# A change to a kernel

A Trainium2 kernel in raw Bass. Each change is traced through the code before it is run; then its result is given, and at the end why.

## The inputs

From the reference program:

~~~python
kernel_name = 'mk_gnn_resnorm_d2_gnn_r8_48f0ff'
~~~

The reference program's inputs, by name, type and shape:

~~~text
x: float32 [6250, 128]
src: int32 [206250]
dst: int32 [206250]
edge_attr_64: float32 [206250, 64]
L0_gnn_W_pre: float32 [320, 128]
L0_gnn_b_pre: float32 [128]
L0_gnn_W_post1: float32 [1664, 128]
L0_gnn_b_post1: float32 [128]
L0_gnn_W_post2: float32 [128, 128]
L0_gnn_b_post2: float32 [128]
L1_gnn_gcn_w: float32 [128, 128]
L1_gnn_gcn_b: float32 [128]
L1_gnn_gat_w: float32 [128, 256]
L1_gnn_att_src: float32 [2, 128]
L1_gnn_att_dst: float32 [2, 128]
L1_gnn_gat_b: float32 [128]
L1_gnn_ln_gamma: float32 [128]
L1_gnn_ln_beta: float32 [128]
~~~

## The kernel

This version passes the check below. Parts that the changes do not touch are left out, as marked.

~~~python
from contextlib import ExitStack
import concourse.bass as bass
from concourse import mybir
F32 = mybir.dt.float32
BF16 = mybir.dt.bfloat16
F16 = mybir.dt.float16
I32 = mybir.dt.int32
ALU = mybir.AluOpType
ACT = mybir.ActivationFunctionType
ds = bass.ds
N = 6250
E = 206250
NP = 6400
NB = NP // 128
CH = 512
NPR = (E + 2 * CH - 1) // (2 * CH)
NCH = 2 * NPR
EP = NCH * CH
COLS = EP // 128
W = 32
WB0 = 64
TMAX = 816
TJ = (TMAX + 127) // 128
TP = TJ * 128
TK = 2 * TMAX + 24
TLESS = 64
BIG = 1.0e30
# ... lines 28 to 32 left out
NW = ND * DW
# ... lines 34 to 41 left out
class Entry:
    def __init__(self, i, o):
        self.i, self.o = i, o
    def at(self, n=0):
        return self.i + (self.o + n)
    def slot(self, m):
        return self.o % m
    def uses(self, m, n=0):
        return (self.i + (self.o + m * (1 + n))) // m
    def first(self, m):
        return isinstance(self.i, int) and self.i + self.o < m
def pipeline(eng, T, U, D, stages):
    for i in range(D):
        for lag, f in stages:
            if i >= lag:
                f(Entry(i // U * U, i % U - lag))
    with eng.bass.Fori(D, T, U, engines=bass.OrderedEngineSet([eng.engine])) as i:
        for k in range(U):
            for lag, f in stages:
                f(Entry(i, k - lag))
    for k in range(D):
        for lag, f in stages:
            if k < lag:
                f(Entry(T, k - lag))
class Chain:
    def __init__(self, eng, sem):
        self.eng, self.sem, self.n = eng, sem, 0
# ... lines 69 to 76 left out
def build(nc, d, out, upto=99):
    with ExitStack() as top:
        def sem(name):
            return top.enter_context(nc.semaphore(name))
        def sbt(stack, name, shape, dt=F32):
            return stack.enter_context(nc.sbuf_tensor(name, shape, dt))
        def pst(stack, name, shape, dt=F32):
            return stack.enter_context(nc.psum_tensor(name, shape, dt))
# ... lines 85 to 94 left out
        XS = dram("XS", [NP, 128])
        RPD = dram("RPD", [NP])
        VL = dram("VL", [EP + 384, 2])
        WTD = dram("WTD", [2, NR * 128])
        TAB = dram("TAB", [NP, 130])
        ADT = dram("ADT", [NP, 2])
        DQ = dram("DQ", [3, NP])
        DEG = dram("DEG", [NP])
        acc = sbt(top, "acc", [128, 5, NP])
        baseF = sbt(top, "baseF", [128, TMAX + 16])
        tb = sbt(top, "tb", [128, 4 * CH], I32)
        ident = sbt(top, "ident", [128, 128])
        iotaW = sbt(top, "iotaW", [128, WB0])
        nid = sbt(top, "nid", [128, 1])
        ones = sbt(top, "ones", [128, 128])
# ... lines 110 to 112 left out
        s_sync = sem("s_sync")
        s_pad = sem("s_pad")
        l_gw = sem("l_gw")
        with ExitStack() as ph:
# ... lines 117 to 132 left out
            rowi = hl[0:1, :, 0:NCH + 1]
# ... lines 134 to 180 left out
            def _(e):
                e.memset(ident[:, :], 0.0).then_inc(p_c, 1)
                e.wait_ge(p_c, 1)
                e.affine_select(out=ident[:, :], in_=ident[:, :], compare_op=ALU.not_equal, fill=1.0,
                                base=0, pattern=[[-1, 128]], channel_multiplier=1).then_inc(p_c, 1)
                e.memset(ones[:, :], 1.0).then_inc(p_c, 1)
# ... lines 187 to 195 left out
                e.iota(odd[:, :], pattern=[[0, 1]], base=0, channel_multiplier=1).then_inc(p_c, 1)
                e.memset(bpre[:, :], 0.0).then_inc(p_c, 1)
                e.memset(vp[:, :], -1.0).then_inc(p_c, 1)
                e.memset(acc[:, 1:3, :], 0.0).then_inc(p_z, 1)
# ... lines 200 to 207 left out
                e.dma_start(tb[0:1, 0:2 * TMAX].rearrange("a (k n) -> a k n", k=2), TBI.rearrange("(a k n) -> a k n", a=1, k=2)[:, :, 0:TMAX]).then_inc(p_fin, 16)
                e.dma_start(baseF[:, 0:TMAX], TBF[0:TMAX].partition_broadcast(128)).then_inc(p_fin, 16)
                e.wait_ge(p_fin, 112)
            @blk.tensor
            def _(e):
                e.wait_ge(p_in, 48)
                e.wait_ge(p_c, 3)
                for b in range(NB):
# ... lines 216 to 222 left out
                    e.matmul(t[:, 128:256], ones[:, :], bpre[:, :], start=False, stop=True).then_inc(p_mm, 1)
# ... lines 224 to 230 left out
            def _(e):
# ... lines 232 to 235 left out
                def chunks(g):
                    n = min(128, NCH - g * 128)
                    e.dma_start(mc[0:n, g % 3, :, :], d["meta"][g * 128:g * 128 + n, :, :]).then_inc(p_mc[g], 16)
# ... lines 239 to 244 left out
                for k in range(8):
                    e.mul(acc[:, 3 + k // 4, k % 4 * 1600:(k % 4 + 1) * 1600], ones[:, 0:1].to_broadcast([128, 1600]), 0.0).then_inc(p_z, 1)
                for b in range(NB):
# ... lines 248 to 251 left out
                    e.copy(stg[:, g % 2, b % 5, :], pw[b % 4][:, 0:256]).then_inc(p_ev, 1)
                for g in range(4):
                    n = min(128, NCH - g * 128)
                    e.wait_ge(p_v, g + 1)
                    e.dma_start(VL[g * 128 * CH:(g * 128 + n) * CH, :].rearrange("(c x) k -> c x k", c=n),
# ... lines 257 to 267 left out
            def _(e):
                ch = Chain(e, p_d)
                R = lambda k: rows[0:1, k, 0:NCH]
                e.wait_ge(p_row, 32)
                ch(e.tensor_copy(R(1), rowi[0:1, 0, 0:NCH]))
                ch(e.tensor_copy(R(2), rowi[0:1, 1, 0:NCH]))
                ch(e.memset(R(6), 1.0))
                ch.sync()
                ch(e.tensor_tensor(rowi[0:1, 0, 0:NCH], R(2), R(1), ALU.subtract))
                ch.sync()
                ch(e.tensor_scalar(rowi[0:1, 1, 0:NCH], rowi[0:1, 0, 0:NCH], 5, None, ALU.arith_shift_right))
                ch.sync()
                Q = lambda k: rows[0:1, k, 0:NPR]
                ch(e.tensor_tensor(Q(3), rowi[0:1, 1, 0:NCH:2], rowi[0:1, 1, 1:NCH:2], ALU.max))
                ch.sync()
                ch(e.tensor_scalar(Q(4), Q(3), 2.0, 2.0, ALU.mult, ALU.add))
                ch.sync()
                ch(e.tensor_tensor_scan(Q(5), Q(6), Q(4), 0.0, ALU.mult, ALU.add))
                ch.sync()
                ch(e.tensor_tensor(Q(0), Q(5), Q(4), ALU.subtract))
                ch.sync()
                for k, m in ((0, 2), (1, 3)):
                    o = rowi[0:1, 0, k:k + 1]
                    ch(e.tensor_scalar(o, rows[0:1, 5, NPR - 1:NPR], float(2 ** m - 1), None, ALU.add))
                    ch.sync()
# ... lines 293 to 298 stand in the diff
                e.wait_ge(p_c, 9)
                ch(e.tensor_scalar(cols[:, 4:5], cols[:, 5:6], float(WB0), float(-WB0), ALU.is_ge, ALU.mult))
                ch.sync()
                ch(e.tensor_tensor(nid[:, :], cols[:, 5:6], cols[:, 4:5], ALU.add))
                ch(e.tensor_copy(ob[:, 0, 0:NPR], pb[0][:, 0:NPR]))
                ch(e.tensor_copy(pf[:, :], pb[1][:, 0:NCH]))
                ch(e.tensor_scalar(odd[:, :], odd[:, :], 1, None, ALU.bitwise_and))
                ch.sync()
                ch(e.tensor_copy(cols[:, 6:7], odd[:, :]))
                ch(e.tensor_tensor(tmp[:, 0, 0:NPR], pf[:, 1:NCH:2], pf[:, 0:NCH:2], ALU.subtract))
                ch.sync()
                ch(e.tensor_scalar(tmp[:, 0, 0:NPR], tmp[:, 0, 0:NPR], float(-W // 2), None, ALU.add))
                ch.sync()
                ch(e.scalar_tensor_tensor(ob[:, 1, 0:NPR], tmp[:, 0, 0:NPR], cols[:, 6:7], pf[:, 0:NCH:2],
                                          ALU.mult, ALU.add))
                ch.sync()
                for j in range(TJ):
                    t = tcol[:, j:j + 1]
                    ch(e.tensor_scalar(tmp[:, 0, 0:NPR], ob[:, 0, 0:NPR], t, None, ALU.is_le))
                    ch.sync()
                    ch(e.tensor_reduce(cols[:, 0:1], tmp[:, 0, 0:NPR], mybir.AxisListType.X, ALU.add))
# ... lines 320 to 324 left out
                    for k in range(2):
                        ch(e.tensor_tensor(tmp[:, 1, 0:NPR], tmp[:, 0, 0:NPR], ob[:, k, 0:NPR], ALU.mult))
                        ch.sync()
                        ch(e.tensor_reduce(cols[:, 1 + k:2 + k], tmp[:, 1, 0:NPR], mybir.AxisListType.X, ALU.add))
                        ch.sync()
                    ch(e.tensor_tensor(cols[:, 3:4], t, cols[:, 1:2], ALU.subtract))
                    ch.sync()
                    ch(e.tensor_scalar(cols[:, 4:5], cols[:, 3:4], float(W // 2), cols[:, 2:3], ALU.mult, ALU.add))
                    ch(e.tensor_scalar(tabf[:, 0, j:j + 1], tabf[:, 0, j:j + 1], 2.0, cols[:, 6:7], ALU.mult, ALU.add))
                    ch.sync()
                    ch(e.tensor_scalar(tabf[:, 1, j:j + 1], cols[:, 4:5], float(N), None, ALU.min))
# ... lines 336 to 343 left out
                ch(e.tensor_scalar(mk2[:, :], mk2[:, :], BIG, None, ALU.mult))
                ch(e.tensor_copy(dp[:, :].bitcast(F32), dn[:, :]))
                ch.raises(p_msk)
                for g in range(4):
                    n = min(128, NCH - g * 128)
# ... lines 349 to 355 left out
                    part = lambda a: a.rearrange("c (s p) -> c s p", s=4)
# ... lines 357 to 392 left out
def wait(e, s, v):
    if not isinstance(v, int) or v > 0:
        e.wait_ge(s, v)
def keep(e, regs, j, b):
    e.reg_mov(regs[j.slot(len(regs))], b)
    return b
def kept(e, regs, j):
    return e.snap(regs[j.slot(len(regs))], min_val=0, max_val=N)
def wait_sync(e, s, v, pad):
    e.wait_ge(s, v)
    e.sem_inc(pad, 1)
def load_T(e, tb, k):
    return e.value_load(tb[0:1, TK + k:TK + k + 1], min_val=NCH - TLESS, max_val=TMAX - TLESS) + TLESS
def chunk_of(e, tb, j):
    return e.value_load(tb[0:1, ds(j.at(), 1)], min_val=0, max_val=NCH - 1)
def pair_of(e, tb, j):
    return e.value_load(tb[0:1, ds(j.at(), 1)], min_val=0, max_val=NCH - 2)
def wait_pair(e, s, j, n):
    if j.o % 2 == 0:
        e.wait_ge(s[j.slot(4) // 2], n * j.uses(4))
def base_of(e, tb, j):
    return e.value_load(tb[0:1, ds(j.at() + TMAX, 1)], min_val=0, max_val=N)
def phase_l0(nc, d, v):
    sbt, pst = v["sbt"], v["pst"]
    used = []
    def sem(name):
        used.append(nc.alloc_semaphore(name=name))
        return used[-1]
    acc, baseF, tb = v["acc"], v["baseF"], v["tb"]
    ident, iotaW, nid, onesb = v["ident"], v["iotaW"], v["nid"], v["onesb"]
    Atab, Btab, MM, MD, DF = v["Atab"], v["Btab"], v["MM"], v["MD"], v["DF"]
    with ExitStack() as ph:
# ... lines 425 to 430 left out
        G = sbt(ph, "G", [128, 4, 4, 128])
# ... lines 432 to 452 left out
        l_g = [v["sem"](f"l_g{k}") for k in range(4)]
# ... lines 454 to 458 left out
        s_a1 = sem("l_a1")
# ... lines 460 to 462 left out
        s_t1 = sem("l_t1")
# ... lines 464 to 471 left out
        s_i = sem("l_i")
        s_pool = v["s_pool"]
        s_pad = v["s_pad"]
        s_sync = v["s_sync"]
        blk = ph.enter_context(nc.Block())
        U, D = 4, 8
        @blk.sync
        def _(e):
            for k in range(4):
                e.dma_start(WB[0:64, k, :], d["wpre"][256:320, :]).then_inc(l_we, 16)
            T = load_T(e, tb, 0)
            regs = [e.alloc_register(f"l_chunk{k}") for k in range(4)]
            def loads(j):
# ... lines 485 to 488 left out
                bases = base_of(e, tb, j), base_of(e, tb, o)
# ... lines 490 to 492 left out
                if not j.first(4):
                    wait_sync(e, l_g[k], 64 * j.uses(4, -1), s_sync)
                    wait_sync(e, l_g[k + 1], 64 * j.uses(4, -1), s_sync)
                e.dma_start(ms[:, two, :], d["meta"][ds(c, 2), :, 0:4].rearrange("a p s -> p a s")).then_inc(l_ms[r], 16)
                if not j.first(4):
                    wait_sync(e, s_p1, done, s_sync)
                e.dma_start(ZR[0:64, two, :].rearrange("p a n -> p (a n)"), d["eft"][:, ds(e0, 2 * CH)]).then_inc(l_in[r], 16)
                for h in range(2):
                    e.dma_start(WB[64:KW, k + h, :], Btab[ds(bases[h], W), :]).then_inc(l_in[r], 16)
                if not j.first(4):
                    wait_sync(e, s_zr, done, s_sync)
                e.dma_start(dstb[64:KW, two, :].rearrange("p a n -> p (a n)"),
                            DF[ds(e0, 2 * CH)].partition_broadcast(W)).then_inc(l_db[r], 16)
            def load_dst(j):
# ... lines 507 to 510 left out
                if not j.first(4):
                    wait_sync(e, s_oh, j.at(-2), s_sync)
                e.dma_start(md[:, k:k + 2, :], MD[ds(c, 2), :, 4:12].rearrange("a p s -> p a s")).then_inc(l_md[k // 2], 16)
            pipeline(e, T, U, D, [(0, loads), (2, load_dst)])
        @blk.gpsimd
        def _(e):
            T = load_T(e, tb, 0)
            def gather(j):
# ... lines 519 to 523 left out
                for s in range(4):
                    e.indirect_dma_start(G[:, k, s, :], None, Atab,
                                         bass.IndirectOffsetOnAxis(ap=ms[:, k, s:s + 1], axis=0)).then_inc(l_g[k], 16)
            pipeline(e, T, U, D, [(0, gather)])
        @blk.vector
        def _(e):
            e.memset(ST[:, :, :, :], 0.0).then_inc(s_i, 1)
            e.memset(SN[:, :, :, :], 0.0).then_inc(s_i, 1)
            halves = ident[:, :].rearrange("p (a h n) -> p a h n", a=2, h=2)
            e.tensor_tensor(I2[:, :, :], halves[:, :, 0, :], halves[:, :, 1, :], ALU.add).then_inc(s_i, 1)
            e.wait_ge(s_i, 3)
            T = load_T(e, tb, 0)
            def d1(j):
                k = j.slot(4)
                wait_pair(e, l_db, j, 16)
                e.tensor_scalar(ZR[64:KW, k, :], dstb[64:KW, k, :], baseF[64:KW, ds(j.at(), 1)], nid[64:KW, 0:1],
                                ALU.subtract, ALU.is_equal).then_inc(s_zr, 1)
            def d2(j):
                wait(e, s_p1, j.at(1))
                wait(e, l_g[j.slot(4)], 64 * j.uses(4))
                e.tensor_tensor(EE[:, j.slot(4), 1, :], Z[:, :],
                                G[:, j.slot(4), :, :].rearrange("p s f -> p (s f)"), ALU.add).then_inc(s_d2, 1)
# ... lines 546 to 564 left out
            regs = [e.alloc_register(f"l_base{k}") for k in range(4)]
            def base(j):
                keep(e, regs, j, base_of(e, tb, j))
            def d4(j, S, n, lo, turn, s_out):
                b = kept(e, regs, j)
                wait(e, s_t1, turn)
# ... lines 571 to 580 left out
        def _(e):
            T = load_T(e, tb, 0)
            def a1(j):
                q = j.slot(4)
                wait(e, s_d2, j.at(1))
                e.activation(EE[:, q, 0, :], EE[:, q, 1, :], ACT.Relu).then_inc(s_r, 1)
                wait(e, s_r, j.at(1))
                e.activation(EE[:, q, 1, :], EE[:, q, 0, :], ACT.Square).then_inc(s_sq, 1)
            def half(j):
                k = j.slot(4)
                wait(e, s_oh, j.at(1))
                e.copy(ohb[:, k, :, :], oh[:, k, 0:4, :]).then_inc(s_a1, 1)
            def masks(j):
# ... lines 594 to 600 left out
                e.dma_start(mm2[:, r, :, :], MM[:, ds(c * CH, 2 * CH)].partition_broadcast(128)).then_inc(l_m[r], 16)
            def back(j, a):
                q = j.slot(2)
                wait(e, s_p3[a], j.at(1))
                e.copy(BS[:, q, a, :], BK[a][:, :]).then_inc(s_a2[a], 1)
# ... lines 606 to 609 left out
            def e1(j):
                wait(e, s_p2, j.at(1))
                if j.first(1):
                    e.wait_ge(s_i, 3)
                if not j.first(2):
                    wait(e, s_t1, j.at(-1))
                q = j.slot(2)
                p = slice(2 * q * W, (2 * q + 2) * W)
                e.copy(SN[p, q, :, :], SS[p, 0:256].rearrange("p (a n) -> p a n", a=2)).then_inc(s_e1, 1)
            def e2(j):
                wait(e, s_p4, j.at(1))
                wait(e, s_t1, j.at(1))
                q = j.slot(2)
                p = slice(2 * (1 - q) * W, 2 * (2 - q) * W)
                e.copy(SN[p, q, :, :], SX[p, 0:256].rearrange("p (a n) -> p a n", a=2)).then_inc(s_e2, 1)
            pipeline(e, T, U, D, [(5, e1), (2, a1), (2, masks), (3, half), (5, a2a), (5, a2b), (6, e2)])
        @blk.tensor
        def _(e):
            e.wait_ge(l_we, 64)
            e.wait_ge(s_i, 3)
            T = load_T(e, tb, 0)
# ... lines 631 to 664 left out
            def t1(j):
                turn(j)
                wait(e, s_a1, j.at(1))
                for s in range(4):
                    mm = e.matmul(TT[:, W * j.slot(2):W * j.slot(2) + W], onesb[:, :], ohb[:, j.slot(4), s, :], start=(s == 0), stop=(s == 3))
                mm.then_inc(s_t1, 1)
            def t2(j):
                if j.o >= -2:
                    wait(e, s_e2, j.at(1))
                    wait(e, s_d4a, T)
                    wait(e, s_d4b, j.at())
                    halves(j).then_inc(s_t1, 1)
# ... lines 677 to 697 left out
def steps(n, stages, before=None):
# ... lines 699 to 712 left out
def phase_n1(nc, d, v):
    sbt, pst = v["sbt"], v["pst"]
    used = []
    def sem(name):
        used.append(nc.alloc_semaphore(name=name))
        return used[-1]
    acc, ident, ones, dinv = v["acc"], v["ident"], v["ones"], v["dinv"]
    iotaW, nid, RPD = v["iotaW"], v["nid"], v["RPD"]
    X1D, XS, DQ, DEG = v["X1D"], v["XS"], v["DQ"], v["DEG"]
    NG = len(GROUPS)
    with ExitStack() as ph:
# ... lines 724 to 786 left out
        def _(e):
            e.dma_start(DEG.rearrange("(a n) -> a n", a=1), acc[0:1, 0, :]).then_inc(s_dg, 16)
# ... lines 789 to 819 left out
        def _(e):
# ... lines 821 to 868 left out
            def a2(g):
                c, n, _ = cols(g)
                q = g % 2
                e.wait_ge(s_sq, g + 1)
                ch(e.scalar_tensor_tensor(std[:, q, 0:n], acc[:, 0, c], 1.0, std[:, q, 0:n], ALU.min, ALU.mult))
                ch.raises(s_a2)
# ... lines 875 to 925 left out
        def _(e):
# ... lines 927 to 937 left out
            def h(g):
# ... lines 939 to 945 left out
                e.activation(xb[:, q, 0:n], xt[:, g % 3, 0:n], ACT.Identity, bias=b2[:, 0:1], scale=2.0).then_inc(s_h, 1)
# ... lines 947 to 950 left out
            def k(g):
                c, n, _ = cols(g)
                e.wait_ge(s_s, g + 1)
                e.copy(acc[:, 1, c], XT[:, 0:n]).then_inc(s_k, 1)
            steps(NG, [(2, h), (4, rs), (6, k), (0, roots)])
        @blk.tensor
        def _(e):
            e.wait_ge(s_dv, 1)
            e.transpose(DG[:, 0:NB], nm[:, 3, :], ident[0:NB, 0:NB]).then_inc(s_tq, 1)
# ... lines 960 to 1007 left out
def phase_sum(nc, d, v):
    sbt, pst = v["sbt"], v["pst"]
    used = []
    def sem(name):
        used.append(nc.alloc_semaphore(name=name))
        return used[-1]
    acc, ident, iotaW = v["acc"], v["ident"], v["iotaW"]
    XS, RPD, VL, WTD, tb, baseF = v["XS"], v["RPD"], v["VL"], v["WTD"], v["tb"], v["baseF"]
    s_sync, s_pool = v["s_sync"], v["s_pool"]
    with ExitStack() as ph:
# ... lines 1018 to 1032 left out
        meta = sbt(ph, "metac", [128, 4, 12], I32)
        G = sbt(ph, "Gc", [128, 4, 4, 128])
# ... lines 1035 to 1037 left out
        S = [pst(ph, f"Sc{k}", [128, 512]) for k in range(2)]
# ... lines 1039 to 1041 left out
        before = rest[:, NB * DB:NB * DB + 4 * NR * RUN]
# ... lines 1043 to 1045 left out
        l_mt = [sem(f"c_mt{k}") for k in range(4)]
        l_g = [v["sem"](f"c_g{k}") for k in range(4)]
        l_r = v["sem"]("c_r")
# ... lines 1049 to 1089 left out
        def _(e):
# ... lines 1091 to 1100 left out
            def load(x):
                k = x.slot(4)
                c = e.value_load(tb[0:1, ds(nth(e, j0, x), 1)], min_val=0, max_val=NCH - 1)
                if not x.first(4):
                    wait_sync(e, l_g[k], 64 * x.uses(4, -1), s_sync)
                    wait_sync(e, s_oh, x.at(-3), s_sync)
                e.dma_start(meta[:, k, :], d["meta"][ds(c, 1), :, :].rearrange("a p s -> (a p) s")).then_inc(l_mt[k], 16)
# ... lines 1108 to 1117 left out
        def _(e):
# ... lines 1119 to 1124 left out
            def gather(x):
                k = x.slot(4)
                wait(e, l_mt[k], 16 * x.uses(4))
# ... lines 1128 to 1130 left out
                for s in range(4):
                    e.indirect_dma_start(G[:, k, s, :], None, XS,
                                         bass.IndirectOffsetOnAxis(ap=meta[:, k, s:s + 1], axis=0)).then_inc(l_g[k], 16)
            e.wait_ge(s_jt, 1)
            X = entries(e)
# ... lines 1136 to 1138 left out
            for g in range(NR):
                e.indirect_dma_start(R[:, g, :], None, VL,
                                     bass.IndirectOffsetOnAxis(ap=wi[:, g:g + 1], axis=0)).then_inc(l_r, 16)
# ... lines 1142 to 1147 left out
        def _(e):
            ch = Chain(e, s_v)
            lo, hi = rr[0:1, 0:NW], rr[0:1, 1:NW + 1]
# ... lines 1151 to 1195 left out
            j0, X = entry0(e), entries(e)
# ... lines 1197 to 1206 left out
            def onehot(x):
                k = x.slot(4)
                wait(e, l_mt[k], 16 * x.uses(4))
# ... lines 1210 to 1215 left out
            def add(x):
                b = e.value_load(tb[0:1, ds(nth(e, j0, x) + TMAX, 1)], min_val=0, max_val=N)
                wait(e, s_mm, x.at(1))
                if not x.first(1):
                    wait(e, s_ad, x.at())
                a = acc[:, 1, ds(b, W)]
                e.tensor_tensor(a, a, S[x.slot(2)][:, 0:W], ALU.add).then_inc(s_ad, 1)
# ... lines 1223 to 1253 left out
        def _(e):
# ... lines 1255 to 1262 left out
            def apart(w, k):
                wait(e, s_m2, w - 1)
                e.activation(away[:, k % 2, :], iotaD[:, 0:128], ACT.Abs, bias=VA[:, 1, 1, ds(w, 1)], scale=-1.0).then_inc(s_aw, 1)
            def onehot(w, k):
                wait(e, s_aw, w + 1)
                e.activation(O1[:, k % 4, 1, :], away[:, k % 2, :], ACT.Relu, bias=one, scale=-1.0).then_inc(s_m2, 1)
# ... lines 1269 to 1287 left out
        def _(e):
            e.sem_inc(s_ap, 2)
            e.wait_ge(s_jt, 1)
            X = entries(e)
# ... lines 1292 to 1297 left out
            def gathered(x):
                k, q = x.slot(4), x.slot(2)
                wait(e, s_oh, x.at(1))
                wait(e, l_g[k], 64 * x.uses(4))
# ... lines 1302 to 1345 left out
def phase_gcn(nc, d, v):
    sem, sbt, pst = v["sem"], v["sbt"], v["pst"]
    acc, ident, ones, dinv = v["acc"], v["ident"], v["ones"], v["dinv"]
    TAB, ADT = v["TAB"], v["ADT"]
    NG = len(GROUPS)
    with ExitStack() as ph:
        gw, gwT, at, gb, w = v["gw"], v["gwT"], v["at"], v["gb"], v["l_gw"]
# ... lines 1353 to 1360 left out
        lr = sbt(ph, "lr", [1, 2, 512])
# ... lines 1362 to 1386 left out
        def _(e):
            e.memset(acc[32:33, 3:5, :], 1.0).then_inc(s_one, 1)
# ... lines 1389 to 1431 left out
        def _(e):
# ... lines 1433 to 1467 left out
            def gg(g):
# ... lines 1469 to 1478 left out
                for h in range(2):
                    ch(e.tensor_tensor(acc[0:1, 3 + h, c], lr[0:1, h, 0:n], LR[h][0:1, 0:n], ALU.max))
                ch.raises(s_g)
            def first(g):
                f1(g)
                if g == 0:
                    e.wait_ge(s_pv, 1)
                    ch(e.tensor_copy(vv[:, 0:2, :].rearrange("p k h -> p (k h)"), PV[:, :]))
                    ch.sync()
                    ch(e.tensor_tensor(vv[:, 2, :], vv[:, 0, :], vv[:, 1, :], ALU.add))
                    ch.raises(s_vv)
            steps(NG, [(1, f2), (0, first), (3, gg)])
        @blk.scalar
        def _(e):
# ... lines 1493 to 1503 left out
            def c1(g):
                c, n, nb = cols(g)
                e.wait_ge(s_t, g + 1)
                for h in range(2):
                    i = e.copy(acc[:, 1 + h, c], HT[:, 0:n])
                i.then_inc(s_c1, 1)
            def scaled(g):
                _, n, _ = cols(g)
                e.wait_ge(s_ab, g + 1)
                if g >= 1:
                    e.wait_ge(s_g, g)
                for h in range(2):
                    i = e.mul(lr[0:1, h, 0:n], LR[h][0:1, 0:n], 0.2)
                i.then_inc(s_lr, 1)
            def store(g):
                c, n, nb = cols(g)
                q = g % 4
                e.wait_ge(s_g, g + 1)
                e.dma_start(TAB[c, :].rearrange("(b p) f -> p b f", p=128), ts[:, q, 0:nb, :]).then_inc(s_o[q], 16)
                e.dma_start(ADT[c, :].rearrange("(b p) f -> p b f", p=128), adt[:, q, 0:nb, :]).then_inc(s_o[q], 16)
# ... lines 1524 to 1559 stand in the diff
        s_t1 = sem("g_t1")
        s_mx = sem("g_mx")
        s_lt0 = sem("g_lt0")
# ... lines 1563 to 1569 stand in the diff
        s_lk = sem("g_lk")
        s_sc = sem("g_sc")
        s_t3 = sem("g_t3")
        s_nl = sem("g_nl")
        s_ex = sem("g_ex")
# ... lines 1575 to 1761 stand in the diff
    NG, NB, R = len(GROUPS), NP // 128, 3
    with ExitStack() as ph:
        gw = sbt(ph, "gw3", [128, 256])
        gb = sbt(ph, "gb3", [128, 3, 128])
        x1 = sbt(ph, "x13", [128, R, 4, 128])
        tt = sbt(ph, "tt3", [128, R, 4, 128])
        tu = sbt(ph, "tu3", [128, R, 4, 128])
        zz = sbt(ph, "zz3", [128, R, 4, 128])
        yy = sbt(ph, "yy3", [128, R, 4, 128])
        oo = sbt(ph, "oo3", [128, R, 4, 128])
        dt = sbt(ph, "dt3", [2 * NB, 128])
        rd = sbt(ph, "rd", [128, 2 * NB])
        bn = sbt(ph, "bn3", [128, 4, 6])
        mv = sbt(ph, "mv3", [128, 2, R, 4, 2])
        rs = sbt(ph, "rs3", [128, 2, R, 4])
        nm = sbt(ph, "nm3", [128, R, 4])
        H = [[pst(ph, f"H{h}{k}", [128, 512]) for k in range(2)] for h in range(2)]
        DN = pst(ph, "DN", [128, 512])
# ... lines 1780 to 1788 left out
        s_p = sem("o_p")
# ... lines 1790 to 1798 left out
        def cols(g):
            o, n = GROUPS[g]
            return slice(o, o + n), n, n // 128
# ... lines 1802 to 1805 left out
        def _(e):
            for h in range(2):
                e.dma_start(dt[h * NB:(h + 1) * NB, :], acc[32:33, 3 + h, :].rearrange("o (b p) -> o b p", p=128)).then_inc(s_den, 16)
# ... lines 1809 to 1816 left out
            def store(g):
# ... lines 1818 to 1824 left out
                else:
                    e.dma_start(out[c.start:N, :], oo[0:N - c.start, q, 0, :]).then_inc(s_o[q], 16)
# ... lines 1827 to 1830 left out
        def _(e):
            e.wait_ge(s_den, 32)
            e.transpose(DN[:, 0:2 * NB], dt[:, :], ident[0:2 * NB, 0:2 * NB]).then_inc(s_td, 1)
# ... lines 1834 to 1848 left out
        def _(e):
# ... lines 1850 to 1878 left out
            def stats0(g):
                e.wait_ge(s_p, g + 1)
# ... lines 1881 to 1904 left out
        def _(e):
            def mean(g):
# ... lines 1907 to 1909 left out
                e.tensor_tensor(tt[:, q, 0:nb, :], tt[:, q, 0:nb, :], tu[:, q, 0:nb, :], ALU.add).then_inc(s_p, 1)
# ... lines 1911 to 1919 left out
        def _(e):
            e.wait_ge(s_rd, 1)
            def head1(g):
                nb, q = cols(g)[2], g % R
                e.wait_ge(s_mm, g + 1)
                if g >= R:
                    e.wait_ge(s_p, g - R + 1)
# ... lines 1927 to 1996 left out
~~~

## The check

Each version is built for the chip and then run in the instruction-level simulator with its race detector on. The run must end, and the outputs must be finite and agree with the reference within bounds. A version can fail by a data race, a semaphore race, a deadlock, NaN or inf, wrong values, a read of memory that it has not written, or a refusal by the build. The simulator fills memory that was never written with NaN and refuses most reads of bytes that still belong to an earlier tile. The race detector takes semaphore waits and drains, with what follows from them, as order. Queue order serves between TensorE's matmuls and transposes, except in the row-tile case below; on another engine it does not order a compute instruction's write after an earlier compute instruction's read, whatever the distance. It also counts as data races, when nothing orders them, two engines on one PSUM bank and 32-partition quadrant, reads included; two matmuls from different row tiles of one tiling mode into one bank and quadrant; and two Pool instructions in which different Q7 cores both read or both write the same 16 partitions, the cores being counted from each operand's start partition. A wait on an engine's compute instruction covers its earlier compute instructions. Most reads of SBUF or PSUM bytes last written under another tensor's name are refused, padding included.

## Change 1, to the kernel above

~~~diff
--- before.py
+++ after.py
@@ -293,6 +293,7 @@
                     ch(e.tensor_scalar(o, o, m, m, ALU.arith_shift_right, ALU.arith_shift_left))
                     ch.sync()
                     ch(e.tensor_scalar(tb[0:1, TK + k:TK + k + 1], o, float(-TLESS), None, ALU.add))
+                ch(e.tensor_scalar(tb[0:1, TK + 2:TK + 3], rowi[0:1, 0, 1:2], 0.5, float(-TLESS // 2), ALU.mult, ALU.add))
                 ch.sync()
                 e.engine_nop().then_inc(p_rw, 1)
                 e.wait_ge(p_bc, 2)
@@ -1524,36 +1525,37 @@
             steps(NG, [(4, store), (2, c1), (1, h), (0, r), (3, scaled)])
             for k in range(4):
                 e.wait_ge(s_o[k], 32 * len(range(k, NG, 4)))
+def load_pairs(e, tb):
+    return e.value_load(tb[0:1, TK + 2:TK + 3], min_val=(NCH - TLESS) // 2, max_val=(TMAX - TLESS) // 2) + TLESS // 2
 def phase_gat(nc, d, v):
     sem, sbt, pst = v["sem"], v["sbt"], v["pst"]
     acc, baseF, tb, iotaW = v["acc"], v["baseF"], v["tb"], v["iotaW"]
     ident, ones, TAB, ADT = v["ident"], v["ones"], v["TAB"], v["ADT"]
     with ExitStack() as ph:
-        meta = sbt(ph, "metat", [128, 8, 12], I32)
-        G = sbt(ph, "Gt", [128, 8, 4, 130])
-        ad = sbt(ph, "ad", [128, 8, 1])
-        iob = sbt(ph, "iobt", [128, 2, W])
-        neq = sbt(ph, "neqt", [128, 2, 4, W])
-        M = sbt(ph, "M", [128, 2, 4, W, 2])
-        i2 = sbt(ph, "i2", [128, 2 * W])
-        lr = sbt(ph, "lrt", [1, 2, 2 * W])
-        TE = sbt(ph, "TE", [128, 2, 256])
-        EX = sbt(ph, "EX", [128, 2, 256])
-        P = sbt(ph, "P", [128, 2, 256])
+        meta = sbt(ph, "metat", [128, 4, 2, 12], I32)
+        G = sbt(ph, "Gt", [128, 4, 4, 2, 130])
+        ad = sbt(ph, "ad", [128, 4, 1])
+        iob = sbt(ph, "iobt", [128, 2, 2, W])
+        neq = sbt(ph, "neqt", [128, 2, 4, 2, W])
+        M = sbt(ph, "M", [128, 2, 4, 2, W, 2])
+        TE = sbt(ph, "TE", [128, 2, CH])
+        EX = sbt(ph, "EX", [128, 2, CH])
+        P = sbt(ph, "P", [128, 2, CH])
+        US = sbt(ph, "US", [128, 2, 128])
         lt = sbt(ph, "lt", [128, 2, 3])
-        ln = sbt(ph, "ln", [1, 2, 2, 2 * W])
-        df = sbt(ph, "df", [1, 2, 2 * W])
-        sc = sbt(ph, "sc", [1, 4, 2 * W])
+        ln = sbt(ph, "ln", [1, 2, 4 * W])
+        df = sbt(ph, "df", [1, 2, 4 * W])
+        sc = sbt(ph, "sc", [1, 4, 4 * W])
         nl = sbt(ph, "nl", [128, 2, 1])
         dsum = sbt(ph, "dsum", [128, 4, 1])
         neg = sbt(ph, "neg", [1, 1])
         MT = [pst(ph, f"MT{k}", [128, CH]) for k in range(2)]
-        LT = pst(ph, "LT", [128, 512])
-        NL = pst(ph, "NL", [128, 512])
         PT = [pst(ph, f"PT{k}", [128, CH]) for k in range(2)]
-        SR = [pst(ph, f"SR{k}", [128, 512]) for k in range(2)]
+        UU = pst(ph, "UU", [128, 512])
+        RW = pst(ph, "RW", [128, 512])
+        FR = [pst(ph, f"FR{k}", [128, 512]) for k in range(2)]
         l_mt = [sem(f"g_mt{k}") for k in range(4)]
-        l_g = [sem(f"g_g{k}") for k in range(8)]
+        l_g = [sem(f"g_g{k}") for k in range(4)]
         s_iob = sem("g_iob")
         s_nq = sem("g_nq")
         s_m = sem("g_m")
@@ -1563,7 +1565,6 @@
         s_lt = sem("g_lt")
         s_a1 = sem("g_a1")
         s_t2 = sem("g_t2")
-        s_ln = sem("g_ln")
         s_l1 = sem("g_l1")
         s_df = sem("g_df")
         s_st = sem("g_st")
@@ -1575,187 +1576,188 @@
         s_t4 = sem("g_t4")
         s_p = sem("g_p")
         s_t5 = sem("g_t5")
+        s_us = sem("g_us")
+        s_t6 = sem("g_t6")
         s_u1 = sem("g_u1")
         s_u = sem("g_u")
         s_i = sem("g_i")
         s_pool = v["s_pool"]
         s_sync = v["s_sync"]
         blk = ph.enter_context(nc.Block())
-        U, D = 8, 8
+        U, D = 4, 8
+        def base(e, j, h):
+            return e.value_load(tb[0:1, ds(j.at() * 2 + (TMAX + h), 1)], min_val=0, max_val=N)
         @blk.sync
         def _(e):
-            T = load_T(e, tb, 1)
+            T = load_pairs(e, tb)
             def load(j):
-                if j.o % 2:
-                    return
-                k = j.slot(8)
-                c = pair_of(e, tb, j)
-                bases = base_of(e, tb, j), base_of(e, tb, Entry(j.i, j.o + 1))
-                if not j.first(8):
-                    wait_sync(e, s_a1, j.at(-6), s_sync)
-                    wait_sync(e, s_lt0, j.at(-6), s_sync)
-                e.dma_start(meta[:, k:k + 2, :], d["meta"][ds(c, 2), :, :].rearrange("a p s -> p a s")).then_inc(l_mt[k // 2], 16)
+                k = j.slot(4)
+                c = e.value_load(tb[0:1, ds(j.at() * 2, 1)], min_val=0, max_val=NCH - 2)
+                bases = base(e, j, 0), base(e, j, 1)
+                if not j.first(4):
+                    wait_sync(e, s_a1, j.at(-3), s_sync)
+                    wait_sync(e, s_lt0, j.at(-3), s_sync)
+                e.dma_start(meta[:, k, :, :], d["meta"][ds(c, 2), :, :].rearrange("a p s -> p a s")).then_inc(l_mt[k], 16)
                 for h in range(2):
-                    e.dma_start(ad[:, k + h, :], ADT[ds(bases[h], W), :].rearrange("(a n) h -> a (n h)", a=1).to_broadcast([2, 2 * W])).then_inc(l_mt[k // 2], 16)
+                    e.dma_start(ad[64 * h:64 * h + 64, k, :], ADT[ds(bases[h], W), :].rearrange("n (h a) -> (n h) a", a=1)).then_inc(l_mt[k], 16)
             pipeline(e, T, U, D, [(0, load)])
         @blk.gpsimd
         def _(e):
-            T = load_T(e, tb, 1)
+            T = load_pairs(e, tb)
             def gather(j):
-                k = j.slot(8)
-                if j.o % 2 == 0:
-                    wait(e, l_mt[k // 2], 48 * j.uses(8))
-                if not j.first(8):
-                    wait(e, s_t5, j.at(-7))
+                k = j.slot(4)
+                wait(e, l_mt[k], 48 * j.uses(4))
+                if not j.first(4):
+                    wait(e, s_t5, j.at(-3))
                 e.sem_inc(s_pool, 1)
-                for s in range(4):
-                    e.indirect_dma_start(G[:, k, s, :], None, TAB,
-                                         bass.IndirectOffsetOnAxis(ap=meta[:, k, s:s + 1], axis=0)).then_inc(l_g[k], 16)
+                for h in range(2):
+                    for s in range(4):
+                        e.indirect_dma_start(G[:, k, s, h, :], None, TAB,
+                                             bass.IndirectOffsetOnAxis(ap=meta[:, k, h, s:s + 1], axis=0)).then_inc(l_g[k], 16)
             pipeline(e, T, U, D, [(0, gather)])
         @blk.vector
         def _(e):
             e.memset(neg[:, :], -1.0).then_inc(s_i, 1)
-            e.tensor_tensor(i2[:, :], ident[:, 0:2 * W], ident[:, 2 * W:4 * W], ALU.add).then_inc(s_i, 1)
-            T = load_T(e, tb, 1)
-            base = {}
-            regs = [e.alloc_register(f"g_base{k}") for k in range(8)]
+            T = load_pairs(e, tb)
+            regs = [[e.alloc_register(f"g_base{k}{h}") for k in range(4)] for h in range(2)]
             L = lambda b: acc[0:1, 3:5, ds(b, W)]
-            UD = lambda b: ((slice(0, 128), acc[:, 1:3, ds(b, W)], 0), (slice(32, 33), acc[32:33, 3:5, ds(b, W)], 4 * W))
-            sr = lambda j, p, o: SR[j.slot(2)][p, o:o + 2 * W].rearrange("p (n h) -> p h n", h=2)
+            row = lambda t, q, h: t[:, q, 64 * h:64 * h + 64].rearrange("p (n h) -> p h n", h=2)
             def window(j):
-                q = j.slot(2)
-                e.tensor_scalar(iob[:, q, :], iotaW[:, 0:W], baseF[:, ds(j.at(), 1)], None, ALU.add).then_inc(s_iob, 1)
+                e.tensor_tensor(iob[:, j.slot(2), :, :], iotaW[:, 0:W].unsqueeze(1).to_broadcast([128, 2, W]),
+                                baseF[:, ds(j.at() * 2, 2)].unsqueeze(2).to_broadcast([128, 2, W]), ALU.add).then_inc(s_iob, 1)
             def outside(j):
-                k, q = j.slot(8), j.slot(2)
-                if j.o % 2 == 0:
-                    wait(e, l_mt[k // 2], 48 * j.uses(8))
+                k, q = j.slot(4), j.slot(2)
+                wait(e, l_mt[k], 48 * j.uses(4))
                 wait(e, s_iob, j.at(1))
-                e.tensor_tensor(neq[:, q, :, :], iob[:, q:q + 1, :].to_broadcast([128, 4, W]),
-                                meta[:, k, 4:8].unsqueeze(2).to_broadcast([128, 4, W]),
+                e.tensor_tensor(neq[:, q, :, :, :], iob[:, q:q + 1, :, :].to_broadcast([128, 4, 2, W]),
+                                meta[:, k, :, 4:8].rearrange("p a s -> p s a").unsqueeze(3).to_broadcast([128, 4, 2, W]),
                                 ALU.not_equal).then_inc(s_nq, 1)
             def masked(j):
-                k, q = j.slot(8), j.slot(2)
-                wait(e, l_g[k], 64 * j.uses(8))
+                k, q = j.slot(4), j.slot(2)
+                wait(e, l_g[k], 128 * j.uses(4))
                 wait(e, s_nq, j.at(1))
                 for h in range(2):
-                    i = e.scalar_tensor_tensor(M[:, q, :, :, h], neq[:, q, :, :], -BIG,
-                                               G[:, k, :, 128 + h:129 + h].to_broadcast([128, 4, W]),
+                    i = e.scalar_tensor_tensor(M[:, q, :, :, :, h].rearrange("p s a n -> p (s a) n"),
+                                               neq[:, q, :, :, :].rearrange("p s a n -> p (s a) n"), -BIG,
+                                               G[:, k, :, :, 128 + h:129 + h].rearrange("p s a c -> p (s a) c").to_broadcast([128, 8, W]),
                                                ALU.mult, ALU.add)
                 i.then_inc(s_m, 1)
             def highest(j):
-                q = j.slot(2)
+                k, q = j.slot(4), j.slot(2)
                 wait(e, s_t1, j.at(1))
-                e.tensor_reduce(lt[:, q, 0:1], MT[q][:, 0:256], mybir.AxisListType.X, ALU.max).then_inc(s_mx, 1)
-            def score(j):
-                k, q = j.slot(8), j.slot(2)
+                e.tensor_reduce(lt[:, q, 0:1], MT[q][:, :], mybir.AxisListType.X, ALU.max).then_inc(s_mx, 1)
                 wait(e, s_mx, j.at(1))
                 e.tensor_tensor(lt[:, q, 1:2], lt[:, q, 0:1], ad[:, k, :], ALU.add).then_inc(s_lt0, 1)
-            def leak_score(j):
-                q = j.slot(2)
                 wait(e, s_lt0, j.at(1))
                 e.scalar_tensor_tensor(lt[:, q, 2:3], lt[:, q, 1:2], 0.2, lt[:, q, 1:2], ALU.mult, ALU.max).then_inc(s_lt, 1)
-            def new_max(j):
+            def maxima(j):
                 q = j.slot(2)
-                base[0] = keep(e, regs, j, base_of(e, tb, j))
+                bases = [keep(e, regs[h], j, base(e, j, h)) for h in range(2)]
                 wait(e, s_t2, j.at(1))
-                if not j.first(1):
-                    wait(e, s_st, j.at())
-                e.tensor_tensor(lr[:, q, :].rearrange("p (n h) -> p h n", h=2), L(base[0]),
-                                LT[0:1, 0:2 * W].rearrange("p (n h) -> p h n", h=2), ALU.max).then_inc(s_l1, 1)
-                wait(e, s_l1, j.at(1))
-                e.tensor_tensor(ln[:, q, :, :], lr[:, q, :].unsqueeze(1).to_broadcast([1, 2, 2 * W]),
-                                LT[0:1, 2 * W:4 * W].unsqueeze(1).to_broadcast([1, 2, 2 * W]), ALU.max).then_inc(s_ln, 1)
-            def step_max(j):
-                q = j.slot(2)
-                wait(e, s_ln, j.at(1))
-                e.tensor_tensor(df[:, q, :].rearrange("p (n h) -> p h n", h=2), L(base[0]),
-                                ln[:, q, 0, :].rearrange("p (n h) -> p h n", h=2), ALU.subtract).then_inc(s_df, 1)
+                wait(e, s_st, j.at() * 2)
+                for h in range(2):
+                    new = RW[0:1, 64 * h:64 * h + 64].rearrange("p (n h) -> p h n", h=2)
+                    if h:
+                        wait(e, s_st, j.at() * 2 + 1)
+                    e.tensor_tensor(row(ln, q, h), L(bases[h]), new, ALU.max).then_inc(s_l1, 1)
+                    wait(e, s_l1, j.at() * 2 + (h + 1))
+                    e.tensor_tensor(row(df, q, h), L(bases[h]), row(ln, q, h), ALU.subtract).then_inc(s_df, 1)
+                    wait(e, s_df, j.at() * 2 + (h + 1))
+                    e.tensor_tensor(L(bases[h]), L(bases[h]), new, ALU.max).then_inc(s_st, 1)
             def leak(j):
                 q = j.slot(2)
                 wait(e, s_a1, j.at(1))
                 e.scalar_tensor_tensor(TE[:, q, :], TE[:, q, :], 0.2, TE[:, q, :], ALU.mult, ALU.max).then_inc(s_lk, 1)
-            def rescale(j):
-                base[1] = kept(e, regs, j)
-                wait(e, s_t5, j.at(1))
-                if not j.first(1):
-                    wait(e, s_u, j.at())
-                for p, a, o in UD(base[1]):
-                    i = e.tensor_tensor(a, a, sr(j, p, 2 * W), ALU.mult)
-                i.then_inc(s_u1, 1)
-            def add(j):
-                wait(e, s_u1, j.at(1))
-                for p, a, o in UD(base[1]):
-                    i = e.tensor_tensor(a, a, sr(j, p, o), ALU.add)
-                i.then_inc(s_u, 1)
-            pipeline(e, T, U, D, [(1, window), (3, leak), (1, outside), (2, highest), (1, masked), (2, score),
-                                  (7, rescale), (2, leak_score), (7, add), (3, new_max), (3, step_max)])
+            def update(j):
+                q = j.slot(2)
+                wait(e, s_t6, j.at(1))
+                for h in range(2):
+                    b = kept(e, regs[h], j)
+                    part = lambda p, o: FR[q][p, o + 64 * h:o + 64 * h + 64].rearrange("p (n h) -> p h n", h=2)
+                    wait(e, s_u, j.at() * 2 + h)
+                    for p, lo, to in ((slice(0, 128), 1, 0), (slice(32, 33), 3, 256)):
+                        a = acc[p, lo:lo + 2, ds(b, W)]
+                        i = e.tensor_tensor(a, a, part(p, 128), ALU.mult)
+                    i.then_inc(s_u1, 1)
+                    wait(e, s_u1, j.at() * 2 + (h + 1))
+                    for p, lo, to in ((slice(0, 128), 1, 0), (slice(32, 33), 3, 256)):
+                        a = acc[p, lo:lo + 2, ds(b, W)]
+                        i = e.tensor_tensor(a, a, part(p, to), ALU.add)
+                    i.then_inc(s_u, 1)
+            pipeline(e, T, U, D, [(2, maxima), (1, window), (1, outside), (2, leak), (1, masked), (4, update), (1, highest)])
         @blk.scalar
         def _(e):
-            T = load_T(e, tb, 1)
-            def a1(j):
-                k, q = j.slot(8), j.slot(2)
-                wait(e, s_mx, j.at(1))
+            T = load_pairs(e, tb)
+            def scores(j):
+                k, q = j.slot(4), j.slot(2)
+                wait(e, s_t1, j.at(1))
+                wait(e, l_mt[k], 48 * j.uses(4))
                 if not j.first(2):
                     wait(e, s_ex, j.at(-1))
-                e.activation(TE[:, q, :], MT[q][:, 0:256], ACT.Identity, bias=ad[:, k, 0:1]).then_inc(s_a1, 1)
-            def a2(j):
-                wait(e, s_df, j.at(1))
+                e.activation(TE[:, q, :], MT[q][:, :], ACT.Identity, bias=ad[:, k, 0:1]).then_inc(s_a1, 1)
+            def factors(j):
+                wait(e, s_df, j.at(1) * 2)
                 e.activation(sc[:, j.slot(4), :], df[:, j.slot(2), :], ACT.Exp).then_inc(s_sc, 1)
-            def keep_max(j):
-                b = base_of(e, tb, j)
-                e.copy(acc[0:1, 3:5, ds(b, W)], ln[:, j.slot(2), 0, :].rearrange("p (n h) -> p h n", h=2)).then_inc(s_st, 1)
-            def a3(j):
+            def weights(j):
                 q = j.slot(2)
                 wait(e, s_t3, j.at(1))
-                e.copy(nl[:, q, :], NL[:, 0:1]).then_inc(s_nl, 1)
+                e.copy(nl[:, q, :], RW[:, 128:129]).then_inc(s_nl, 1)
                 wait(e, s_lk, j.at(1))
                 wait(e, s_nl, j.at(1))
                 e.activation(EX[:, q, :], TE[:, q, :], ACT.Exp, bias=nl[:, q, 0:1],
                              accum_out=dsum[:, j.slot(4), :]).then_inc(s_ex, 1)
-            def a4(j):
+            def turned(j):
                 q = j.slot(2)
                 wait(e, s_t4, j.at(1))
-                e.copy(P[:, q, :], PT[q][:, 0:256]).then_inc(s_p, 1)
-            pipeline(e, T, U, D, [(5, a4), (4, a3), (2, a1), (3, a2), (3, keep_max)])
+                e.copy(P[:, q, :], PT[q][:, :]).then_inc(s_p, 1)
+            def sums(j):
+                wait(e, s_t5, j.at(1))
+                e.copy(US[:, j.slot(2), :], UU[:, 0:128]).then_inc(s_us, 1)
+            pipeline(e, T, U, D, [(3, turned), (2, factors), (2, weights), (3, sums), (1, scores)])
         @blk.tensor
         def _(e):
-            e.wait_ge(s_i, 2)
-            T = load_T(e, tb, 1)
+            e.wait_ge(s_i, 1)
+            T = load_pairs(e, tb)
             def t1(j):
                 q = j.slot(2)
                 wait(e, s_m, j.at(1))
                 if not j.first(2):
                     wait(e, s_a1, j.at(-1))
-                for s in range(2):
+                for s in range(4):
                     m = e.transpose(MT[q][:, s * 128:(s + 1) * 128],
-                                    M[:, q, 2 * s:2 * s + 2, :, :].rearrange("p s n h -> p (s n h)"), ident[:, :])
+                                    M[:, q, s, :, :, :].rearrange("p a n h -> p (a n h)"), ident[:, :])
                 m.then_inc(s_t1, 1)
             def t2(j):
                 wait(e, s_lt, j.at(1))
-                e.transpose(LT[0:1, 0:4 * W], lt[:, j.slot(2), 2:3], ident[:, :]).then_inc(s_t2, 1)
+                e.transpose(RW[0:1, 0:128], lt[:, j.slot(2), 2:3], ident[:, :]).then_inc(s_t2, 1)
             def t3(j):
-                wait(e, s_ln, j.at(1))
-                e.matmul(NL[:, 0:1], ln[:, j.slot(2), :, :].rearrange("p s n -> p (s n)"), neg[:, :],
-                         start=True, stop=True).then_inc(s_t3, 1)
+                wait(e, s_l1, j.at(1) * 2)
+                e.matmul(RW[:, 128:129], ln[:, j.slot(2), :], neg[:, :], start=True, stop=True).then_inc(s_t3, 1)
             def t4(j):
                 q = j.slot(2)
                 wait(e, s_ex, j.at(1))
-                for s in range(2):
+                for s in range(4):
                     m = e.transpose(PT[q][:, s * 128:(s + 1) * 128], EX[:, q, s * 128:(s + 1) * 128], ident[:, :])
                 m.then_inc(s_t4, 1)
             def t5(j):
-                k, q = j.slot(8), j.slot(2)
+                k, q = j.slot(4), j.slot(2)
                 wait(e, s_p, j.at(1))
+                wait(e, s_us, j.at())
+                for s in range(4):
+                    for h in range(2):
+                        m = e.matmul(UU[64 * h:64 * h + 64, 0:128], P[:, q, s * 128 + 64 * h:s * 128 + 64 * h + 64], G[:, k, s, h, 0:128],
+                                     start=(s == 0), stop=(s == 3))
+                m.then_inc(s_t5, 1)
+            def t6(j):
+                k, q = j.slot(4), j.slot(2)
+                wait(e, s_us, j.at(1))
                 if not j.first(2):
-                    wait(e, s_u, j.at(-1))
-                e.matmul(SR[q][:, 2 * W:4 * W], ones[0:1, :], sc[:, j.slot(4), :], start=True, stop=True)
-                e.matmul(SR[q][0:64, 4 * W:6 * W], dsum[:, j.slot(4), :].to_broadcast([128, 64]), i2[:, :],
-                         start=True, stop=True)
-                for s in range(4):
-                    m = e.matmul(SR[q][:, 0:2 * W], G[:, k, s, 0:128], P[:, q, s * 2 * W:(s + 1) * 2 * W],
-                                 start=(s == 0), stop=(s == 3))
-                m.then_inc(s_t5, 1)
-            pipeline(e, T, U, D, [(6, t5), (4, t4), (1, t1), (3, t3), (2, t2)])
+                    wait(e, s_u, j.at(-1) * 2)
+                e.transpose(FR[q][:, 0:128], US[:, q, :], ident[:, :])
+                e.matmul(FR[q][:, 128:256], ones[0:1, :], sc[:, k, :], start=True, stop=True)
+                e.matmul(FR[q][0:64, 256:384], dsum[:, k, :].to_broadcast([128, 64]), ident[:, :],
+                         start=True, stop=True).then_inc(s_t6, 1)
+            pipeline(e, T, U, D, [(2, t2), (3, t5), (2, t3), (1, t1), (2, t4), (3, t6)])
 def phase_n3(nc, d, v, out):
     sem, sbt, pst = v["sem"], v["sbt"], v["pst"]
     acc, ident, X1D = v["acc"], v["ident"], v["X1D"]
~~~

### Trace

1. The hunks in order.
- Setup hunk: one new VectorE write of `tb[0:1, TK+2:TK+3]`, the pair count less 32, from `rowi[0:1,0,1:2]`.
- Allocation hunk: adds `load_pairs`. `meta`, `G`, `ad` get 4 pair slots. `M`, `neq`, `iob`, `TE`, `EX`, `P`, `ln`, `df`, `sc` widen. `US` is new, `i2` and `lr` go. PSUM `LT`, `NL`, `SR` become `UU`, `RW`, `FR[0..1]`. `l_g` has 4 semaphores.
- Semaphore hunks: `s_ln` goes, `s_us` and `s_t6` come.
- Body hunk: `U, D = 4, 8`, and every engine's stages are rewritten per pair. `a1` becomes `scores` with other waits. `keep_max` moves from ScalarE into `maxima`. `t2` and `t3` both write `RW`.

2. Count and indices. NPR = 207273 // 1024 = 202, NCH = 404, TK = 1656. Column 1658 lies inside `tb` (2048 wide) and outside the DMA's 0:1632. The source was written by the shift with m = 3, and a `ch.sync()` follows that shift. The chunk count is a multiple of 8, so the pair count is a multiple of 4 = U. Its bounds are 170+32 = 202 to 376+32 = 408. The last entry is at most j = 407: `window` reads `baseF` 814:816, within the loaded 0:816, and `base` reads `tb` column 814+816+1 = 1631 < 1632. Both stay in written bytes.

3. Space and legality. PSUM: `MT` 2, `PT` 2, `UU`, `RW`, `FR` 2 make 8 tensors of 512 fp32, 8 banks. `G` is 4·4·2·130·4 = 16640 bytes before and after. The other tiles grow by about 10 KiB, and no total can be formed from the printed lines. The `(s a)` merges have strides 128/64 in `M`, 64/32 in `neq` and 260/130 in `G`, so each merges. Each VectorE instruction has at most one PSUM input (`new`, `part`, `MT`). In `t5`, `lhsT` is [128, 64], the output 64 partitions at start 0 or 64, `rhs` [128, 128]. In `t3`, `ln[:, q, :]` is [1, 128] and the output [128, 1]. The shapes agree.

4. Load counts. `load` issues 3 DMAs on `l_mt[k]`, 48 per use. `gather` issues 8 on `l_g[k]`, 128 per use, and `masked` waits for `128 * j.uses(4)`. At j = 4, `load` waits `s_a1 >= 1` and `s_lt0 >= 1`. `highest(0)` follows `outside(0)` and `masked(0)` on VectorE, and `masked(0)` waited for the gathers that read `meta` slot 0, so that slot is free. `gather(4)` waits `s_t5 >= 1`, the last reader of `G` slot 0. `ad[64h:64h+64, k, :]` receives 32·2 = 64 values per half, all 128 partitions.

5. Who may touch bank `MT[q]` at once? The removed `a1` began with `wait(e, s_mx, j.at(1))`, which held ScalarE until VectorE's reduce of `MT[q]` had finished. The new lines are:
- `highest`: `wait(e, s_t1, j.at(1))`, then `e.tensor_reduce(lt[:, q, 0:1], MT[q][:, :], ...)`.
- `scores`: `wait(e, s_t1, j.at(1))`, `wait(e, l_mt[k], 48 * j.uses(4))`, for j ≥ 2 `wait(e, s_ex, j.at(-1))`, then `e.activation(TE[:, q, :], MT[q][:, :], ...)`.

Trip i = 1, entry 0: ScalarE's stages with lags 3, 2, 2, 3 have not started, so `scores(0)` is its first datapath instruction. It waits `s_t1 >= 1` and `l_mt[0] >= 48`. VectorE runs `window(0)`, `outside(0)`, `masked(0)`, `highest(0)`. Its first wait on ScalarE is `s_a1` in `leak(0)`, at i = 2, after the reduce. Both engines are released by the same `s_t1` increment.

Is a middle trip ordered? For j = 10, `scores` waits `s_ex >= 9`. It follows `weights(9)`, which waits `s_lk >= 10`, and `factors(9)`, which waits `s_df >= 20`. `leak(9)` and `maxima(9)` stand before `highest(10)` in VectorE's trip 11, so neither wait covers it. In the other direction, `highest(10)` follows `leak(9)`, which covers only `scores(9)`.

The Trainium skill, "PSUM — Partial Sum Buffer", states that a ScalarE read with a VectorE read on one bank and quadrant collides, and the check counts reads too. Both instructions read all 128 partitions of `MT[q]` with no order between them, from entry 0 on.

6. Bank `RW`. `t2(j)` writes partition 0, columns 0:128. `t3(j)` writes all partitions, column 128. `maxima(j)` reads `new` twice per half: once with `.then_inc(s_l1, 1)` and once in the last line with `.then_inc(s_st, 1)`. `t3(0)` waits `s_l1 >= 2`, raised by the first instruction of h = 1. The third instruction of h = 1 still reads `RW[0:1, 64:128]` after that. On TensorE `t3(j)` follows `t2(j)` and `t5(j-1)`, whose waits `s_p` and `s_us` come from ScalarE work issued before `factors(j)`. No wait on `s_st` exists on TensorE. So a TensorE write and a VectorE read meet in quadrant 0 of `RW`. The copy `RW[:, 128:129]` in `weights(0)` is behind `s_df >= 2` and `s_t3 >= 1` only, and is also unordered with that read. This second conflict arises at trip 2.

7. Is the next `t2` safe? `t2(j)` waits `s_lt >= j+1`; `highest(j)` follows `maxima(j-1)` in the same VectorE trip, which covers its reads. `t4(j-1)` earlier waited `s_ex >= j`, which covers ScalarE's copy from `RW`. That reuse is ordered.

8. `MT` reuse, `UU`, `FR`. `t1(j)` waits `s_a1 >= j-1` and `s_m >= j+1`; `masked(j)` follows `highest(j-2)`. In `t5` the two groups sit in quadrants 0–1 and 2–3, each with its own `start=(s == 0)`, and groups in different quadrants keep separate written bits. `wait(e, s_us, j.at())` holds `t5(j)` behind `sums(j-1)`. `t6(j)` waits `s_u >= 2(j-1)`, the two increments per entry through `update(j-2)`. `update` reads `FR` partition 32 at columns 256:384, inside the 0:64 partitions written.

9. Can the stages block each other? In trip i, `maxima(i-2)` needs `t2(i-2)`, which needs `highest` of trip i-1. `t5(i-3)` needs `turned(i-3)`, which needs `t4` of trip i-1. `t3(i-2)` needs `maxima(i-2)`, `t1(i-1)` needs `masked(i-1)`, and `masked` precedes `update(i-4)`, which needs `t6` of trip i-1. `highest(i-1)` needs `t1(i-1)`. `t4(i-2)` needs `weights(i-2)`, fed by `t3` and `leak`. `t6(i-3)` needs `sums(i-3)` and `update` of trip i-1. Every need points to an earlier position, and the epilogue of 8 trips exceeds the largest lag of 4.

10. Weighing. Shapes, banks, counts and the stage order show no refusal and no cycle in the printed lines. Two PSUM conflicts remain, both unordered on every schedule. The first to be met is the pair of reads of `MT[0]` by `highest(0)` and `scores(0)` at trip 1, left by the loss of the `s_mx` wait. The conflict on `RW` between `t3(0)` and the `s_st` instruction follows one trip later. The version is expected to build and then be stopped by the race detector with a PSUM bank conflict.

Verdict before the run: it fails with a data race (chance of passing: 3 in 100).

### Result

The version failed with a data race.

~~~text
PsumBankConflict: PSUM bank conflict (core 0): Activation READ(MT0) and the earlier DVE READ(MT0) both use PSUM bank 0, partitions 0-31, and nothing orders them: the earlier instruction is DVE instruction #6239 and engine Activation is only synchronized with DVE instructions through #6238.
Prior Instruction I-11921 : DVE TensorReduce wait:S[g_t1]>=1 out=[dt.float32@lt_set:[[6, 128], [1, 1]]] in=[dt.float32@MT0_set:[[512, 128], [1, 512]]] op=AluOpType.max axis=AxisListType.X  update:S[g_mx]++1
Current Instruction I-13372 : ACT Activation wait:S[g_mt0]>=48 out=[dt.float32@TE_set:[[1024, 128], [1, 512]]] in=[dt.float32@MT0_set:[[512, 128], [1, 512]], dt.float32@ad_set:[[4, 128], [1, 1]], 1, 0] func=ActivationFunctionType.Identity  update:S[g_a1]++1
~~~

## Trying a fix

Step 5 found this: Activation reads MT0, bank 0, ordered only through DVE #6238, while TensorReduce is #6239. ScalarE must wait on `s_mx` again. Step 6's conflict on `RW` is the same slip: `t3` must wait on `s_st`, raised by VectorE's last read of that bank.

~~~diff
--- before.py
+++ after.py
@@ -1691,5 +1691,5 @@
             def scores(j):
                 k, q = j.slot(4), j.slot(2)
-                wait(e, s_t1, j.at(1))
+                wait(e, s_mx, j.at(1))
                 wait(e, l_mt[k], 48 * j.uses(4))
                 if not j.first(2):
@@ -1732,5 +1732,5 @@
                 e.transpose(RW[0:1, 0:128], lt[:, j.slot(2), 2:3], ident[:, :]).then_inc(s_t2, 1)
             def t3(j):
-                wait(e, s_l1, j.at(1) * 2)
+                wait(e, s_st, j.at(1) * 2)
                 e.matmul(RW[:, 128:129], ln[:, j.slot(2), :], neg[:, :], start=True, stop=True).then_inc(s_t3, 1)
             def t4(j):
~~~

`s_mx >= j+1` follows the reduce, which itself waited for `t1(j)`, so all MT accesses are ordered. `s_st >= 2(j+1)` follows both halves' reads of `RW` and also the writes of `ln`. Neither wait closes a cycle: `highest` and `maxima` need only earlier TensorE stages. VectorE orders each semaphore's increments by its own waits. No tile grows. Later reuse looks ordered; a numerical fault or one in left-out lines remains possible. Chance of passing: 86 in 100.

The patched version passed the check.

The run confirms that the two waits together pass; the `RW` wait was not tested alone, and the patched version was not run on a chip. The patch cures the fault. It gives up the overlap of `scores` with the reduce, and of `t3` with the last update of the maxima. For `MT`, a wait on `s_a1` before the reduce in `highest` would also order the pair.

## Why change 1 failed

The rule comes from the Trainium skill, "PSUM — Partial Sum Buffer": two engines may not access one bank and 32-partition quadrant at once, reads against reads included. Before the change, `a1` began with `wait(e, s_mx, j.at(1))`, and `LT` and `NL` were separate tensors of one full bank each.

A chip would be harmed: by that page, overlapping reads raise `PSUM_COLLISION` (status 1004) and mostly return wrong data. One increment releases both reads here, so overlap is likely (not run on a chip).

The trace in hindsight. The forecast was right. Step 5 decided it.

Two side remarks are off. Step 3 says the other tiles "grow by about 10 KiB"; the shapes give 11248 bytes, about 11 KiB. Step 1 lists `ln` among tiles that "widen"; it holds 256 floats before and after.

The result settles the space total that step 3 could not form from the printed lines: the version built. The `RW` conflict of step 6 was not reached in the failing run; the `s_st` wait in `t3` of the patched version closes it, though no run tested that wait alone.

To carry over. When a wait on another engine's access is moved or replaced, or when results come to share a PSUM bank, list every engine that touches each PSUM bank and quadrant. The accesses of each pair of engines need an order there, direct or through other waits, two readers included.
